# A change to a kernel

A Trainium2 kernel in raw Bass. Each change is traced through the code before it is run; then its result is given, and at the end why.

## The inputs

From the reference program:

~~~python
kernel_name = 'mk_gnn_resnorm_d4_gnn_r8_2c6a7d'
~~~

The reference program's inputs, by name, type and shape:

~~~text
x: float32 [12500, 32]
src: int32 [400000]
dst: int32 [400000]
edge_attr_2: float32 [400000, 2]
edge_attr_3: float32 [400000, 3]
edge_attr_5: float32 [400000, 5]
edge_weight: float32 [400000]
edge_weight1: float32 [400000, 1]
L0_gnn_W: float32 [6, 8, 8]
L1_gnn_weight: float32 [4, 4, 32, 32]
L2_gnn_g: float32 [32, 96]
L2_gnn_mu: float32 [3, 2]
L2_gnn_sigma: float32 [3, 2]
L2_gnn_root: float32 [32, 32]
L2_gnn_bias: float32 [32]
L3_gnn_w1: float32 [1, 64]
L3_gnn_b1: float32 [64]
L3_gnn_w2: float32 [64, 384]
L3_gnn_b2: float32 [384]
~~~

## The kernel

This version passes the check below. Parts that the changes do not touch are left out, as marked.

~~~python
import concourse.bass as bass
from concourse import mybir
from contextlib import ExitStack
import math
F32 = mybir.dt.float32
I32 = mybir.dt.int32
U32 = mybir.dt.uint32
BF16 = mybir.dt.bfloat16
ALU = mybir.AluOpType
ACT = mybir.ActivationFunctionType
AX = mybir.AxisListType
N, E = 12500, 400000
P = 128
TP = E // P
NP, NJ = 125, 100
T = 25
# ... lines 17 to 37 left out
def nth4(i, k):
    return i + 1 + k // 4
# ... lines 40 to 44 left out
    def up(self, by=1):
        self.n += by
        return self.h
    def now(self):
        return self.n
def gnn_kernel(nc, x, src, dst, ea2, ea3, ea5, ew, ew1, W0, W1, G2, MU, SG, ROOT, BIAS, w1, b1, w2, b2, out):
    ctx = ExitStack()
    with ctx:
# ... lines 53 to 58 left out
        def sem(name):
            if name not in sems:
                sems[name] = ctx.enter_context(nc.semaphore("m_" + name))
            return sems[name]
# ... lines 63 to 90 left out
        ident = sb("ident", [P, P])
# ... lines 92 to 119 left out
        psall = ctx.enter_context(nc.psum_tensor("psall", [P, 4096], F32))
        ps = [psall[:, 512 * i:512 * i + 512] for i in range(8)]
        dv = Count(sem("dv"))
        idle = sem("idle")
        idle2 = sem("idle2")
        mk = {}
        barriers = {}
        def barrier(e, name):
# ... lines 128 to 130 left out
            e.sem_inc(idle2 if name == "sync" else idle, 1)
        def held(e):
            e.sem_inc(idle, 1)
# ... lines 134 to 141 left out
        cv = Carve()
        dsti, dstf, q2 = cv(TP, I32), cv(TP), cv(TP)
        cv = Carve(17900)
# ... lines 145 to 158 left out
        cv = Carve(10350)
# ... lines 160 to 164 left out
        assert cv.at <= 15400
        TOP = ARENA - 9400
        ct = Carve(TOP)
        hi, lo = ct(TP), ct(TP)
        O = [ct(320).bitcast(BF16).rearrange("p (s b) -> p s b", s=5)[:, :, 0:125] for _ in range(5)]
        tm = ct(640).rearrange("p (s b) -> p s b", s=5)[:, :, 0:125]
        trib, ntrib, oneb = (ct(64).bitcast(BF16) for _ in range(3))
        zr = ct(640)
        h5 = hi.rearrange("p (t s) -> p s t", s=5)
        iop = ps[7][:, 256:381]
        iob = iop.unsqueeze(1).to_broadcast([P, 5, 125])
        R5s = psall[:, 0:640].rearrange("p (s b) -> p s b", s=5)[:, :, 0:125]
        swa, spos = dsti.bitcast(F32), q2
        swi = lo.bitcast(I32)
        cv = Carve()
# ... lines 180 to 187 left out
        assert cv.at <= TOP
        hv = hb_.rearrange("p (s b) -> p s b", s=5)
        cv = Carve()
        class Spread:
            pass
        S1 = Spread()
        S1.inj = [cv(32 * T) for _ in range(4)]
        S1.at = [cv(2 * T) for _ in range(4)]
        S1.si = [cv(32 * (T + 1)) for _ in range(2)]
# ... lines 197 to 207 stand in the diff
        S1.wt, S1.wl = cv(128), cv(128)
        assert cv.at <= TOP
        S1.tv = ps[7][:, 0:4 * T]
        S1.cen = ps[7][:, 200:204]
        S1.mr = psall[:, 2048:2048 + 32 * (T + 1)]
        S1.mrv = S1.mr.rearrange("p (f t) -> p f t", f=32)
        QUADS = [(4 * g, 4) for g in range(6)] + [(24, 1)]
        cv = Carve()
# ... lines 216 to 219 left out
        F1.row = [cv(T * NJ) for _ in range(2)]
# ... lines 221 to 225 left out
        assert cv.at <= ARENA
# ... lines 227 to 230 left out
        cv = Carve()
# ... lines 232 to 235 left out
        L0.at = [cv(T * 9) for _ in range(3)]
        L0.si = [cv(32 * (T + 1)) for _ in range(2)]
        L0.so = [cv(32 * (T + 1)) for _ in range(2)]
        L0.row = [cv(32 * T) for _ in range(2)]
        L0.work = cv(7 * T * 24 + T * 32)
        L0.bm = part(cv(T), 0, 1)
        assert cv.at <= 21400, cv.at
        cv = Carve(21400)
        L0.gb.append(cv(T * 128))
        L0.at.append(cv(T * 9))
        L0.idx.append(cv(T, U32))
        assert cv.at <= TOP, cv.at
        L0.s1x, L0.sn, L0.Q, L0.a0 = part(ps[6], 0, 5), part(ps[6], 125, 3), part(ps[6], 200, 9), part(ps[6], 425, 1)
        L0.siv = [a.rearrange("p (f t) -> p f t", f=32) for a in L0.si]
        L0.sov = [a.rearrange("p (f t) -> p f t", f=32) for a in L0.so]
        L0.sit = [a[:, :, 1:T + 1].rearrange("p f t -> p t f") for a in L0.siv]
        cv = Carve()
# ... lines 253 to 257 left out
        L2.si = cv(32 * (T + 1))
        L2.row = [cv(32 * T) for _ in range(B2)]
        L2.work = cv(T * 96)
        L2.siv = L2.si.rearrange("p (f t) -> p f t", f=32)
        L2.sit = L2.siv[:, :, 1:T + 1].rearrange("p f t -> p t f")
        L2.dirs, L2.at, L2.YS = cv(TB * 3), cv(TB * 2), cv(TB * 9)
# ... lines 264 to 266 left out
        L2.so = [cv(32 * (T + 1)) for _ in range(B2)]
        L2.sov = [a.rearrange("p (f t) -> p f t", f=32) for a in L2.so]
        L2.GSP = part(ps[6], 0, 3, TB)
        mr = [psall[:, 1024 * a:1024 * a + 32 * (T + 1)] for a in (1, 2)]
        mrv = [a.rearrange("p (f t) -> p f t", f=32) for a in mr]
        last_so = {0: L0.sov[0], 2: L2.sov[B2 - 1]}
        cv = Carve()
# ... lines 274 to 278 left out
        L3.ds = [cv(P * T) for _ in range(2)]
        L3.sif, L3.sof, L3.mrf = ([cv(32 * (T + 1)) for _ in range(2)] for _ in range(3))
        L3.si, L3.so, L3.mr = ([a.rearrange("p (f t) -> p f t", f=32) for a in b] for b in (L3.sif, L3.sof, L3.mrf))
        L3.sit = [a[:, :, 1:T + 1].rearrange("p f t -> p t f") for a in L3.si]
        L3.row = [cv(32 * T) for _ in range(2)]
# ... lines 284 to 293 left out
        GROUPS = [(5 * (g // 2) + 3 * (g % 2), 3 - g % 2) for g in range(10)]
# ... lines 295 to 304 left out
        def after(e):
            e.wait_ge(dv.h, dv.now())
# ... lines 307 to 365 left out
        def vector_between(e):
# ... lines 367 to 378 left out
            wt = tb[0][0]
# ... lines 380 to 402 left out
            at = [37]
# ... lines 404 to 471 left out
        def vector_runs(e):
            e.wait_ge(sem("pe_setup"), 3)
            e.tensor_scalar(mfix[:, :], ps[6][:, 128:256], dlast, None, ALU.is_equal).then_inc(dv.up(), 1)
            after(e)
            e.tensor_tensor(mfix[:, :], mfix[:, :], tri[:, :], ALU.mult).then_inc(dv.up(), 1)
        def onehot(e, n, sl):
            return e.tensor_tensor(O[sl], h5[:, :, bass.ds(n, 1)].to_broadcast([P, 5, 125]), iob, ALU.is_equal)
        def vector_starts(e):
            e.tensor_copy(hb_.rearrange("p (s b) -> p s b", s=5), R5s).then_inc(dv.up(), 1)
            after(e)
            e.tensor_reduce(tot, hv.rearrange("p s b -> p b s"), AX.X, ALU.add).then_inc(dv.up(), 1)
# ... lines 483 to 487 left out
            e.tensor_scalar(tli, tli, 7, None, ALU.arith_shift_right).then_inc(dv.up(), 1)
# ... lines 489 to 494 left out
            e.tensor_tensor(bst, cum, tls, ALU.subtract).then_inc(dv.up(), 1)
# ... lines 496 to 507 left out
            for b in range(0, 125, 25):
                after(e)
                e.tensor_tensor(
                    big.rearrange("p (t b) -> p t b", t=27), cum[0:NP, b:b + 25].unsqueeze(1).to_broadcast([NP, 27, 25]),
                    tid[0:NP].unsqueeze(2).to_broadcast([NP, 27, 25]), ALU.is_le).then_inc(dv.up(), 1)
                after(e)
                e.tensor_reduce(bst[0:NP, 0:27], big.rearrange("p (t b) -> p t b", t=27), AX.X, ALU.add).then_inc(dv.up(), 1)
# ... lines 515 to 521 left out
            e.tensor_scalar(lst[0:NP, 0:1], ps[6][0:NP, 0:1], -1.0, None, ALU.add).then_inc(dv.up(), 1)
            e.tensor_scalar(lst[0:NP, 1:2], ps[6][0:NP, 1:2], 0.0, float(5 * E), ALU.is_equal, ALU.mult).then_inc(dv.up(), 1)
            e.tensor_scalar(gof[0:NP, 3:4], ps[6][0:NP, 1:2], -1.0, ps[6][0:NP, 0:1], ALU.mult, ALU.add).then_inc(dv.up(), 1)
# ... lines 525 to 530 left out
            e.tensor_reduce(mean[0:NP, 0:1], gof[0:NP, 0:3], AX.X, ALU.add).then_inc(dv.up(), 1)
# ... lines 532 to 534 left out
            e.tensor_tensor(lst[0:NP, 0:1], lst[0:NP, 0:1], lst[0:NP, 1:2], ALU.add).then_inc(dv.up(), 1)
            after(e)
            e.memset(var[:, 0:32], float(5 * E)).then_inc(dv.up(), 1)
            after(e)
            e.tensor_scalar(var[0:NP, 0:32], io125[0:NP, 0:32], float(Q1), lst[0:NP, 0:1], ALU.mult, ALU.add).then_inc(dv.up(), 1)
            after(e)
            e.tensor_copy(endb[:, :], var[:, 0:32]).then_inc(dv.up(), 1)
# ... lines 542 to 553 stand in the diff
                if name:
# ... lines 555 to 621 stand in the diff
            prev()
            up(e.tensor_copy(pq, pi))
            prev()
            up(e.scalar_tensor_tensor(out=pa, in0=pq, scalar=float(NT1), in1=pa, op0=ALU.mult, op1=ALU.add))
            prev()
            up(e.tensor_copy(S1.adr[s4], pa), "adr")
            assert dv.n - n0 == PER1, dv.n - n0
        def vector_spread(e):
            e.memset(S1.mrv[:, :, 0:1], 0.0).then_inc(dv.up(), 1)
            e.tensor_copy(S1.cen, cst[:, 0:4]).then_inc(dv.up(), 1)
# ... lines 632 to 643 stand in the diff
        def v2_sum(c, b):
            return c * PER2 + (mk["base2"] + {0: 12, 1: 18, 2: 23, 3: 28, 4: 34}[b])
        def numbers2(k, b):
            return F1.rowv[k % 2][:, :, 5 * b:5 * b + 5, 32:33]
        def vector_rows2(e, c, i, k, b):
            if b == 0:
                e.wait_ge(sem(f"ro1_{k % 2}"), nth2(i, k) * 16)
            e.wait_ge(sem("q_y"), c * 5 + (b + 6))
            e.tensor_tensor(F1.OHv[b], numbers2(k, b).to_broadcast([P, 4, 5, NJ]),
                            iop[:, 0:NJ].unsqueeze(1).unsqueeze(1).to_broadcast([P, 4, 5, NJ]), ALU.is_equal).then_inc(dv.up(), 1)
        def vector_sums2(e, c, i, k, b):
# ... lines 655 to 659 left out
            for j in range(5):
                t = 5 * b + j
                so_far = F1.row[s2][:, NJ * t - NJ:NJ * t] if t else F1.row[1 - s2][:, NJ * T - NJ:NJ * T]
                e.wait_ge(dv.h, v2_sum(c, b) - (5 - j) if j else (v2_sum(c, b - 1) if b else v2_sum(c - 1, 4)))
                e.scalar_tensor_tensor(out=F1.row[s2][:, NJ * t:NJ * t + NJ], in0=so_far, scalar=F1.ms[s2][:, t:t + 1],
                                       in1=ps[(k + b) % 4][:, NJ * j:NJ * j + NJ], op0=ALU.mult, op1=ALU.add).then_inc(dv.up(), 1)
        def vector_chunk2(e, c, i, k):
            i_ = 0 if i is None else i
            vector_rows2(e, c, i_, k, 0)
            if i is None:
                e.wait_ge(dv.h, v2_rows(0, 0))
                e.sem_inc(dv.up(5), 5)
            else:
                vector_sums2(e, c - 1, i, k - 1, 4)
            vector_rows2(e, c, i_, k, 2 if k % 2 else 4)
            vector_sums2(e, c, i_, k, 0)
            if k % 2:
                vector_rows2(e, c, i_, k, 4)
            else:
                e.wait_ge(dv.h, v2_rows(c, 4) - 1)
                e.sem_inc(dv.up(), 1)
            for b in range(1, 4):
                vector_sums2(e, c, i_, k, b)
        def vector_fold(e):
            for a in range(2):
                e.memset(F1.row[a], 0.0).then_inc(dv.up(), 1)
# ... lines 686 to 692 left out
            e.sem_inc(dv.h, 1)
            vector_sums2(e, NC1 - 1, NC1 // 4 - 1, 4, 4)
            dv.n = v2_sum(NC1 - 1, 4)
        def vector_root(e, b):
# ... lines 697 to 699 left out
            e.tensor_tensor(to, fr, biasg[0:NP, :].unsqueeze(1).to_broadcast([NP, nj, 32]), ALU.add).then_inc(dv.up(), 1)
        def vector_table2(e, b):
            j0, nj = PARTS[b]
            after(e)
            for n in range(j0, j0 + nj):
                xrv = xr[0:NP, 32 * n:32 * n + 32]
                e.wait_ge(sem("t2_out"), n + 1)
                e.tensor_tensor(xrv, xrv, ps[n % 6][0:NP, 96:128], ALU.add).then_inc(dv.up(), 1)
# ... lines 708 to 717 left out
        def vector_chunk0(e, c, i, k):
            s, s2 = k % 4, k % 2
            tv = lambda o, w_: L0.at[s][:, o * T:(o + w_) * T].rearrange("p (t c) -> p t c", t=T)
# ... lines 721 to 835 left out
        def vector_chunk2l(e, i, k, last):
            g0 = L2.gb[k].rearrange("p (t c) -> p t c", t=T)
            c = i * B2 + k
            prev = L2.sov[(k - 1) % B2]
# ... lines 840 to 894 left out
        def vector_chunk3(e, c, i, k, first=False, last=False):
# ... lines 896 to 904 left out
            def mul(g):
                t0, n = GROUPS[g]
# ... lines 907 to 929 left out
            def red(g):
                t0, n = GROUPS[g]
# ... lines 932 to 1020 left out
        def vector_ends_of(e, layer):
            barrier(e, "vector")
            if layer != 1:
                so_ = L3.so[0] if layer == 3 else last_so[layer]
# ... lines 1025 to 1057 left out
        def vector_norm(e, layer, b):
            j0, nj = PARTS[b]
            X, A, Q = (a[0:NP, 32 * j0:32 * (j0 + nj)] for a in (xs, agg, ta))
# ... lines 1061 to 1065 left out
            if layer == 2:
# ... lines 1067 to 1069 left out
                e.tensor_tensor(X, A, xr[0:NP, 32 * j0:32 * (j0 + nj)], ALU.add).then_inc(dv.up(), 1)
            elif layer != 1:
                e.tensor_tensor(X, X, A, ALU.add).then_inc(dv.up(), 1)
            after(e)
            e.tensor_reduce(M, X3, AX.X, ALU.add).then_inc(dv.up(), 1)
# ... lines 1075 to 1077 left out
            e.tensor_tensor(X3, X3, each(M), ALU.subtract).then_inc(dv.up(), 1)
            after(e)
            e.tensor_tensor(Q, X, X, ALU.mult).then_inc(dv.up(), 1)
            after(e)
            e.tensor_reduce(V, Q3, AX.X, ALU.add).then_inc(dv.up(), 1)
# ... lines 1083 to 1125 left out
        def scalar_table(e, layer):
            _, st, xT = tb[layer]
            w = 128 if layer == 0 else 96
            def turned(g):
# ... lines 1130 to 1133 left out
                e.activation(xT[s], ps[6 + s][:, 0:NP], ACT.Copy).then_inc(sem(f"t{layer}_xT"), 1)
            turned(0)
            for g in range(25):
                if layer == 2 and g in (6, 12):
                    scalar_root(e, 1, g // 6 + 1)
                if g < 24:
                    turned(g + 1)
                for q in range(4):
                    n = 4 * g + q
                    e.wait_ge(sem(f"t{layer}_mm"), n + 1)
# ... lines 1144 to 1173 stand in the diff
            e.sem_inc(sem("p1_x"), 1)
# ... lines 1175 to 1184 stand in the diff
            e.activation(F1.ms[s2], xr[:, bass.ds(c * T, T)], ACT.Copy).then_inc(sem("q_m"), 1)
            e.wait_ge(sem(f"ro1_{s2}"), nth2(0 if i is None else i, k) * 16)
            for b in (3,) if k % 2 else (2, 3):
                e.wait_ge(sem("q_y"), c * 5 + (b + 6))
                for g in range(4):
                    for j in range(5):
                        m = e.activation(F1.OHv[b][:, g, j], io125[:, 0:NJ], ACT.Abs, scale=-1.0, bias=F1.rowv[s2][:, g, 5 * b + j, 32:33])
# ... lines 1192 to 1194 left out
            if i is not None:
                scalar_store2(e, c - 1, k - 1)
        def scalar_store2(e, c, k):
            e.wait_ge(dv.h, v2_sum(c, 4))
            e.sem_inc(idle2, 1)
            e.dma_start(fold_d.rearrange("(p t) n -> p (t n)", p=P)[:, bass.ds(c * (T * NJ), T * NJ)] if not isinstance(c, int) else
                        fold_d.rearrange("(p t) n -> p (t n)", p=P)[:, c * (T * NJ):(c + 1) * (T * NJ)], F1.row[k % 2]).then_inc(sem(f"rowd1_{k % 2}"), 16)
        def scalar_fold(e):
            for a in range(2):
                e.sem_inc(sem(f"rowd1_{a}"), 16)
# ... lines 1205 to 1212 left out
        def scalar_hidden3(e, i, k, c):
# ... lines 1214 to 1216 left out
            e.activation(L3.HS[s2][0:64], L3.ds[s2][0:64], ACT.Relu, scale=w1c[:, 0:1], bias=w1c[:, 1:2]).then_inc(sem("ac_h"), 1)
        def scalar_frames3(e, i, k):
            s2 = k % 2
            e.wait_ge(sem(f"fr3_{s2}"), nth2(i, k) * 16)
            e.activation(ps[7][:, 225 * s2:225 * s2 + 225], L3.fr[s2], ACT.Copy).then_inc(sem("ac_M"), 1)
        def scalar_split3(e, c, k):
# ... lines 1223 to 1225 left out
            e.activation(G[:, :, 0:8], L3.gb[k % 4][:, :, 0:8], ACT.Copy)
            e.activation(G[:, :, 8:16], gv[:, :, 0], ACT.Copy)
            e.activation(GE[:, :, 0, 0:8], gv[:, :, 2], ACT.Copy, scale=-1.0)
            e.activation(GE[:, :, 1, 0:8], gv[:, :, 1], ACT.Copy)
            e.activation(GE[:, :, :, 8:16], gv[:, :, 1:3], ACT.Copy).then_inc(sem("ac_G"), 1)
        def scalar_part3(e, c, k):
            e.wait_ge(dv.h, v3(c - 1, "r9"))
            e.wait_ge(sem("ac_V"), c + 1)
            e.activation(L3.si[(k - 1) % 2][:, :, 0:1], L3.so[k % 2][:, :, T:T + 1], ACT.Copy)
            e.activation(L3.sit[(k - 1) % 2][:, :, 0:8], L3.sums[(k - 1) % 2][:, :, 0:8], ACT.Copy)
        def scalar_vectors3(e, c, k):
            e.wait_ge(sem("pe_b"), c + 2)
            e.activation(L3.sit[(k - 1) % 2][:, :, 8:32], L3.rot.rearrange("p (t f) -> p t f", t=T), ACT.Copy).then_inc(sem("ac_B"), 1)
        def scalar_sums3(e, c, k):
# ... lines 1240 to 1242 left out
            e.activation(to[:, :, 0:3, 16:32], L3.vs[:, 96:192].rearrange("p (a t c) -> p a t c", a=2, t=3), ACT.Copy).then_inc(sem("ac_V"), 1)
        def scalar_row3(e, c, i, k):
            p2 = (k - 1) % 2
            e.wait_ge(dv.h, v3(c, "sc"))
            e.wait_ge(sem(f"rowd3_{p2}"), nth2(i, k - 1) * 16)
            e.activation(L3.row[p2].rearrange("p (t f) -> p t f", t=T), L3.so[p2][:, :, 1:T + 1].rearrange("p f t -> p t f"), ACT.Copy).then_inc(sem("rowc3"), 1)
            e.wait_ge(sem("rowc3"), c + 2)
            at = (c - 1) * (T * 32)
            e.dma_start(scan_d.rearrange("(p t) f -> p (t f)", p=P)[:, at:at + T * 32] if isinstance(c, int) else
                        scan_d.rearrange("(p t) f -> p (t f)", p=P)[:, bass.ds(at, T * 32)], L3.row[p2]).then_inc(sem(f"rowd3_{p2}"), 16)
        def scalar_chunk3(e, c, i, k, first=False, last=False):
# ... lines 1254 to 1292 left out
        def scalar_row0(e, c, i, k, s2):
# ... lines 1294 to 1297 left out
            at = (c - 1) * (T * 32)
# ... lines 1299 to 1315 left out
        def scalar_chunk2l(e, i, k, last):
# ... lines 1317 to 1329 left out
            at = c * (T * 32)
# ... lines 1331 to 1352 left out
        def scalar_ends_of(e, layer):
# ... lines 1354 to 1356 left out
            for b, (j0, nj) in enumerate(PARTS):
                if layer != 1 or b < 2:
                    scalar_root(e, layer, b)
                if layer == 2:
# ... lines 1361 to 1363 left out
                    e.activation(to[:, :, 8:32].rearrange("p n (j v) -> p n j v", j=3), fr[:, :, 8:32].rearrange("p n (v j) -> p n j v", j=3), ACT.Copy).then_inc(sem("t3_in"), 1)
# ... lines 1365 to 1382 left out
        def tensor_heads(e):
            e.wait_ge(dv.h, mk["heads"])
            for c in range(CB):
                m = e.matmul(ps[6][0:NP, 256:256 + NJ], ohh[:, c], ohl[:, c], start=c == 0, stop=c == CB - 1)
            m.then_inc(sem("pe_setup"), 1)
            e.wait_ge(dv.h, mk["hcum"])
            e.matmul(ps[6][0:NP, 400:401], tri[0:NP, 0:NP], hcum[0:NP, NJ - 1:NJ], start=True, stop=True).then_inc(sem("pe_setup"), 1)
        def tensor_runs(e):
            e.wait_ge(dv.h, mk["dg"])
            e.matmul(ps[6][:, 128:256], ones[:, :], dg, start=True, stop=True).then_inc(sem("pe_setup"), 1)
        def tensor_table(e, layer):
            wt, _, xT = tb[layer]
# ... lines 1395 to 1398 left out
            for g in range(25):
                s = g % 2
                for h in ((0, 1) if g == 0 else (g + 1,)):
                    if h > 1:
                        e.wait_ge(sem(f"t{layer}_xT"), h - 1)
                    if h < 25:
                        if layer == 2:
                            e.wait_ge(dv.h, mk[1, "xs", min(h // 6, 3)])
                        e.transpose(ps[6 + h % 2][:, 0:NP], xs[0:NP, 128 * h:128 * h + 128], ident[0:NP, 0:NP]).then_inc(sem(f"t{layer}_tr"), 1)
                e.wait_ge(sem(f"t{layer}_xT"), g + 1)
                for q in range(4):
# ... lines 1410 to 1415 left out
                    e.matmul(ps[n % 6][0:NP, 0:128], xT[s][32 * q:32 * q + 32], wt[32 * q:32 * q + 32], start=True, stop=True).then_inc(sem(f"t{layer}_mm"), 1)
        def both(e, lhsT, rhs, start):
            e.matmul(R5s[:, 0:4], lhsT, rhs[:, 0:4], start=start, stop=True, skip_group_check=True)
            return e.matmul(R5s[:, 4], lhsT, rhs[:, 4], start=start, stop=True, skip_group_check=True)
        def tensor_starts(e):
            e.wait_ge(dv.h, mk["starts"])
            both(e, ones[0:1, :], hv[0:1], True).then_inc(sem("rk"), 10)
# ... lines 1423 to 1472 stand in the diff
                m = both(e, oneb, O[q], False)
            m.then_inc(sem("cnt_pe"), 1)
        def tensor_chunk2(e, c, k):
            s2 = k % 2
            for b in range(5):
                if b in (0, 4) or b == 2 and k % 2:
# ... lines 1479 to 1484 left out
                for j in range(5):
                    for g in range(4):
                        m = e.matmul(ps[(k + b) % 4][32 * g:32 * g + 32, NJ * j:NJ * j + NJ], F1.rowv[s2][:, g, 5 * b + j, 0:32],
                                     F1.OHv[b][:, g, j], start=True, stop=True)
                m.then_inc(sem("q_y"), 1)
        def tensor_fold(e):
            e.sem_inc(sem("q_y"), 10)
# ... lines 1492 to 1496 left out
        def tensor_turn3(e, buf, j, name):
            for a, b in ((0, 312), (312, T * 24)):
                m = e.matmul(L3.rot[:, a:b], ident[:, :], buf[j][:, a:b], start=j == 0, stop=j == 2, skip_group_check=True)
            if j == 2:
                m.then_inc(sem(name), 1)
        def tensor_chunk3(e, c, k, first=False, last=False):
            hv_ = L3.HS[k % 2].rearrange("h (p t) -> h p t", p=P)
            def radial(g):
                t0, n = GROUPS[g]
# ... lines 1506 to 1508 left out
                for t in range(n):
                    m = e.matmul(ps[BANK[g] + t][:, 0:384], hv_[:, :, t0 + t], L3.w2v if g in ONPE else w2r[:, :], start=True, stop=True)
                m.then_inc(sem("pe_r"), 1)
            def back(q):
                if first:
# ... lines 1514 to 1518 left out
            def along(j):
                if last:
# ... lines 1521 to 1630 left out
        def gpsimd_chunk1(e, c, i, k):
            s4 = k % 4
            e.wait_ge(dv.h, v1(c, "adr"))
            held(e)
            e.wait_ge(sem("p1_lo"), c + 1)
# ... lines 1636 to 1710 left out
        def gpsimd_ends_of(e, layer):
# ... lines 1712 to 1714 left out
            if layer != 1:
                e.indirect_dma_start(frow[:, :], None, scan_d, bass.IndirectOffsetOnAxis(ap=fe[:, 0:1], axis=0)).then_inc(sem(f"frow{layer}"), 16)
                e.wait_ge(dv.h, mk[layer, "frow"])
                e.indirect_dma_start(scan_d, bass.IndirectOffsetOnAxis(ap=fe[:, 0:1], axis=0), frow[:, :], None).then_inc(sem(f"frow{layer}"), 16)
# ... lines 1719 to 1721 left out
            if layer == 1:
                for f in range(32):
                    e.indirect_dma_start(
                        agg[:, NJ * f:NJ * f + NJ], None, fold_d,
                        bass.IndirectOffsetOnAxis(ap=endb[:, f:f + 1], axis=0), bounds_check=P * Q1 - 1, oob_is_err=False).then_inc(sem("ng1"), 16)
                return
            for b, (j0, nj) in enumerate(PARTS):
                for j in range(j0, j0 + nj):
                    e.indirect_dma_start(
                        agg[:, 32 * j:32 * j + 32], None, scan_d,
                        bass.IndirectOffsetOnAxis(ap=endi[:, j:j + 1], axis=0), bounds_check=E - 1, oob_is_err=False).then_inc(sem(f"ng_{b}"), 16)
            if layer == 0:
                for b, (j0, nj) in enumerate(PARTS):
                    e.wait_ge(dv.h, mk[0, "xs", b])
                    if b == 2:
                        e.wait_ge(sem("st_x1"), 64)
                        e.indirect_dma_start(frow[:, :], None, X1_d, bass.IndirectOffsetOnAxis(ap=d0i[:, :].bitcast(U32), axis=0)).then_inc(sem("ld_d0"), 16)
                        for s in range(4):
                            e.indirect_dma_start(
                                S1.pay[s][:, 0:32], None, scan_d, bass.IndirectOffsetOnAxis(ap=fe[:, 0:1], axis=0)).then_inc(sem(f"sc{s}"), 16)
# ... lines 1742 to 1768 left out
        def sync_table(e, layer):
            wt, st, _ = tb[layer]
            if layer == 0:
                e.wait_ge(dv.h, mk["wt0"])
                for k in (0, 2):
                    e.dma_start(wt[0:8, (0 if k == 0 else 8):(8 if k == 0 else 16)], W0[k]).then_inc(sem("ld_w0"), 16)
                for j in range(3):
                    for k, o in ((1, 16), (3, 40), (5, 64)):
                        e.dma_start(wt[8 + j:8 + j + 22:3, o + j:o + j + 22:3], W0[k]).then_inc(sem("ld_w0"), 16)
                for q in range(5):
                    e.dma_start(wt[8 + q % 3:8 + q % 3 + 22:3, 88 + q:88 + q + 36:5], W0[4]).then_inc(sem("ld_w0"), 16)
                sync_loads(e)
                e.wait_ge(dv.h, mk["wt0s"])
            else:
                e.dma_start(wt[0:32, 0:96], G2).then_inc(sem("ld_w2"), 16)
                e.dma_start(wt[0:32, 96:128], ROOT).then_inc(sem("ld_w2"), 16)
                e.wait_ge(sem("ld_w2"), 32)
            for q in range(1, 4):
                e.dma_start(wt[32 * q:32 * q + 32], wt[0:32]).then_inc(sem(f"ld_wt{layer}"), 16)
# ... lines 1788 to 1790 left out
                e.wait_ge(sem(f"t{layer}_out"), 4 * g + 4)
                e.dma_start(tab.rearrange("(p j) c -> p (j c)", p=NP)[:, w * g:w * g + w], st[s][0:NP]).then_inc(sem(f"t{layer}_st{s}"), 16)
            for s in range(4):
                e.wait_ge(sem(f"t{layer}_st{s}"), 16 * (7 if s == 0 else 6))
        def sync_chunk1(e, c, k):
            s4 = k % 4
# ... lines 1797 to 1803 stand in the diff
            barrier(e, "sync")
            sync_chunk1(e, 0, 0)
            with e.Fori(0, 31) as i:
                for k in range(1, 5):
                    sync_chunk1(e, i * 4 + k, k)
        def sync_chunk2(e, c, k):
            s2 = k % 2
            e.wait_ge(sem("q_y"), c * 5 + 5)
            e.sem_inc(idle2, 1)
            e.dma_start(F1.rows[s2].rearrange("p (g w) -> p g w", g=4),
                        pay_d.rearrange("(p g q) c -> p g (q c)", p=P, g=4)[:, :, bass.ds(c * (33 * T), 33 * T)]).then_inc(sem(f"ro1_{s2}"), 16)
# ... lines 1815 to 1820 left out
        def sync_rows3(e, c, i, k):
            s = k % 4
            e.wait_ge(dv.h, v3(c - 4, "mA0"))
            e.sem_inc(idle2, 1)
            e.dma_start(L3.idx[s].bitcast(I32), src_v[:, bass.ds(c * T, T)]).then_inc(sem(f"ix3_{s}"), 16)
        def sync_attr3(e, c, k):
            s = k % 2
            e.dma_start(L3.fr[s], Y_d[:, bass.ds(c * (T * 9), T * 9)]).then_inc(sem(f"fr3_{s}"), 16)
            e.dma_start(L3.ds[s][0:64], ew_d.rearrange("(o c) -> o c", o=1)[:, bass.ds(c * (P * T), P * T)].to_broadcast([64, P * T])).then_inc(sem(f"ds3_{s}"), 16)
        def sync_edges3(e):
            with e.Fori(0, 31) as i:
                for k in range(1, 5):
# ... lines 1833 to 1835 left out
                    e.sem_inc(idle2, 1)
                    e.wait_ge(sem("ac_h"), c)
                    e.sem_inc(idle2, 1)
# ... lines 1839 to 1841 left out
        def sync_chunk0(e, c, i, k):
            s = k % 4
            e.wait_ge(dv.h, v0(c - 4, "g"))
            e.sem_inc(idle2, 1)
            e.dma_start(L0.idx[s].bitcast(I32), src_v[:, bass.ds(c * T, T)]).then_inc(sem(f"ix_{s}"), 16)
            for o, w_, a_ in ((0, 1, ew1), (1, 3, ea3), (4, 5, ea5)):
                e.dma_start(L0.at[s][:, o * T:(o + w_) * T], a_.rearrange("(p t) d -> p (t d)", p=P)[:, bass.ds(c * (T * w_), T * w_)]).then_inc(sem(f"at0_{s}"), 16)
            if i is None:
# ... lines 1850 to 1852 left out
            e.dma_start(pay_d.rearrange("(p t) c -> p (t c)", p=P)[:, bass.ds(lo_, 33 * n)], agg[:, 0:33 * n]).then_inc(sem("fill_p"), 16)
            e.dma_start(inj_d[0:E, :].rearrange("(p t) f -> p (t f)", p=P)[:, bass.ds(c * 800, 800)], agg[:, 924:1724]).then_inc(sem("fill_z"), 16)
# ... lines 1855 to 1861 left out
        def sync_attr2(e, i):
            e.dma_start(L2.at, ea2.rearrange("(p t) d -> p (t d)", p=P)[:, bass.ds(i * (TB * 2), TB * 2)]).then_inc(sem("at2"), 16)
            e.dma_start(L2.dirs, ea3.rearrange("(p t) d -> p (t d)", p=P)[:, bass.ds(i * (TB * 3), TB * 3)]).then_inc(sem("dr2"), 16)
        def sync_index2(e, i, k):
            e.dma_start(L2.idx[k].bitcast(I32), src_v[:, bass.ds(i * TB + k * T, T)]).then_inc(sem(f"ix_{k}"), 16)
        def sync_after2(e, i, k, n):
            e.wait_ge(dv.h, vl2(i, k, n))
            e.sem_inc(idle2, 1)
        def sync_edges2(e):
            barrier(e, "sync")
            e.sem_inc(sem("yst"), 16)
# ... lines 1873 to 1963 left out
~~~

## The check

Each version is built for the chip and then run in the instruction-level simulator with its race detector on. The run must end, and the outputs must be finite and agree with the reference within bounds. A version can fail by a data race, a semaphore race, a deadlock, NaN or inf, wrong values, a read of memory that it has not written, or a refusal by the build. The simulator fills memory that was never written with NaN and refuses most reads of bytes that still belong to an earlier tile. The race detector takes semaphore waits and drains, with what follows from them, as order. Queue order serves between TensorE's matmuls and transposes, except in the row-tile case below; on another engine it does not order a compute instruction's write after an earlier compute instruction's read, whatever the distance. It also counts as data races, when nothing orders them, two engines on one PSUM bank and 32-partition quadrant, reads included; two matmuls from different row tiles of one tiling mode into one bank and quadrant; and two Pool instructions in which different Q7 cores both read or both write the same 16 partitions, the cores being counted from each operand's start partition. A wait on an engine's compute instruction covers its earlier compute instructions. Most reads of SBUF or PSUM bytes last written under another tensor's name are refused, padding included.

## Change 1, to the kernel above

~~~diff
--- before.py
+++ after.py
@@ -197,11 +197,11 @@
         S1.so = [cv(32 * (T + 1)) for _ in range(2)]
         S1.siv = [a.rearrange("p (f t) -> p f t", f=32) for a in S1.si]
         S1.sov = [a.rearrange("p (f t) -> p f t", f=32) for a in S1.so]
-        S1.xb = cv(128 * T)
+        S1.xb = [cv(128 * T) for _ in range(2)]
         S1.xT = [cv(512) for _ in range(2)]
         S1.yw = [cv(512) for _ in range(2)]
         S1.tent = cv(8 * T)
-        S1.tu = cv(4 * T)
+        S1.tu = [cv(4 * T) for _ in range(2)]
         S1.pay = [cv(33 * T) for _ in range(4)]
         S1.adr = [cv(T, U32) for _ in range(4)]
         S1.pq, S1.pi, S1.pa = cv(T), cv(T, I32), cv(T)
@@ -542,12 +542,38 @@
             e.wait_ge(sem("ld_kc"), 16 * 4)
             e.tensor_tensor(xr[:, 1:Q1], kc[:, 1:Q1], kc[:, 0:Q1 - 1], ALU.is_equal).then_inc(dv.up(), 1)
             e.memset(xr[:, 0:1], 0.0).then_inc(dv.up(), 1)
-        PER1 = 41
+        PER1 = 43
         ST = {}
+        OUTERS = {"oA": (0, 8), "oB": (8, 12), "oC": (12, 20), "oD": (20, T)}
+        OUTER_OF = ("oA", "oA", "oB", "oC", "oC", "oD", "oD")
         def v1(c, name):
             return c * PER1 + (mk["base1"] + ST[name])
-        def vector_chunk1(e, c, i, k):
-            s4, s2 = k % 4, k % 2
+        def ahead1(c, name):
+            return v1(c - 1, name)
+        def vector_tent1(e, c, i, k):
+            s4 = k % 4
+            e.wait_ge(sem(f"at1_{s4}"), nth4(i, k) * 16)
+            e.wait_ge(sem("p1_b"), c * 2 + 2)
+            return e.tensor_tensor(S1.tent.rearrange("p (q m) -> p q m", m=4), S1.at[s4].unsqueeze(2).to_broadcast([P, 2 * T, 4]),
+                                   S1.cen.unsqueeze(1).to_broadcast([P, 2 * T, 4]), ALU.subtract)
+        def vector_carry1(e, k):
+            return e.tensor_copy(S1.siv[k % 2][:, :, 0:1], S1.sov[(k + 1) % 2][:, :, T:T + 1])
+        def vector_scan1(e, c, k):
+            e.wait_ge(sem("p1_si"), c + 5)
+            return e.tensor_tensor_scan(S1.so[k % 2], S1.mr, S1.si[k % 2], 0.0, ALU.mult, ALU.add)
+        def vector_outer1(e, c, k, name):
+            t0, t1 = OUTERS[name]
+            so_ = S1.sov[k % 2][:, :, 1:T + 1].rearrange("p f t -> p t f")
+            xb = S1.xb[k % 2].rearrange("p (t b f) -> p t b f", t=T, b=4)
+            tv = S1.tv.rearrange("p (t b) -> p t b", t=T)
+            e.wait_ge(sem("p1_t"), (c - 1) * 7 + 7)
+            return e.tensor_tensor(xb[:, t0:t1], so_[:, t0:t1].unsqueeze(2).to_broadcast([P, t1 - t0, 4, 32]),
+                                   tv[:, t0:t1].unsqueeze(3).to_broadcast([P, t1 - t0, 4, 32]), ALU.mult)
+        def vector_row1(e, c, q):
+            e.wait_ge(sem("rk"), c * 10 + (2 * q + 2))
+            return onehot(e, c * 5 + q, q)
+        def vector_chunk1(e, c, i, k, last):
+            s4, n = k % 4, k + 1
             n0 = dv.n
             def up(ins, name=None):
                 ins.then_inc(dv.up(), 1)
@@ -555,67 +581,74 @@
                     ST[name] = dv.n - n0
             def prev():
                 e.wait_ge(dv.h, c * PER1 + (mk["base1"] + dv.n - n0))
-            so_ = S1.sov[s2][:, :, 1:T + 1].rearrange("p f t -> p t f")
-            xb = S1.xb.rearrange("p (t b f) -> p t b f", t=T, b=4)
-            tv = S1.tv.rearrange("p (t b) -> p t b", t=T)
-            tu = S1.tu.rearrange("p (t a) -> p t a", t=T)
+            tu = S1.tu[k % 2].rearrange("p (t a) -> p t a", t=T)
             pq, pi, pa, ai = S1.pq, S1.pi, S1.pa, S1.adr[s4].bitcast(I32)
             pay = S1.pay[s4].rearrange("p (t c) -> p t c", c=33)
-            def outer(t0, t1, name):
-                up(e.tensor_tensor(xb[:, t0:t1], so_[:, t0:t1].unsqueeze(2).to_broadcast([P, t1 - t0, 4, 32]),
-                                   tv[:, t0:t1].unsqueeze(3).to_broadcast([P, t1 - t0, 4, 32]), ALU.mult), name)
-            def row(q):
-                e.wait_ge(sem("rk"), c * 10 + (2 * q + 2))
-                up(onehot(e, c * 5 + q, q), f"oh{q}")
             def rank(q):
                 e.wait_ge(sem("rk"), c * 10 + (2 * q + 11))
-                prev()
                 up(e.tensor_tensor(tm, O[q], R5s, ALU.mult), f"tm{q}")
                 prev()
                 up(e.tensor_reduce(pq[:, 5 * q:5 * q + 5].unsqueeze(2), tm, AX.X, ALU.add))
             def mix(g):
-                t0, n = QUADS[g]
+                t0, m = QUADS[g]
                 yb = (k + g) % 2
-                y = ps[2 + yb][:, 0:128 * n].rearrange("p (t o a) -> p t o a", t=n, a=4)
-                w = S1.yw[yb][:, 0:128 * n]
+                y = ps[2 + yb][:, 0:128 * m].rearrange("p (t o a) -> p t o a", t=m, a=4)
+                w = S1.yw[yb][:, 0:128 * m]
                 e.wait_ge(sem("p1_y"), c * 7 + (g + 3))
-                up(e.tensor_tensor(w.rearrange("p (t o a) -> p t o a", t=n, a=4), y,
-                                   tu[:, t0:t0 + n].unsqueeze(2).to_broadcast([P, n, 32, 4]), ALU.mult), f"mx{g}")
+                up(e.tensor_tensor(w.rearrange("p (t o a) -> p t o a", t=m, a=4), y,
+                                   tu[:, t0:t0 + m].unsqueeze(2).to_broadcast([P, m, 32, 4]), ALU.mult), f"mx{g}")
                 prev()
-                up(e.tensor_reduce(pay[:, t0:t0 + n, 0:32], w.rearrange("p (t o a) -> p t o a", t=n, a=4), AX.X, ALU.add))
-            e.wait_ge(sem(f"at1_{s4}"), nth4(0 if i is None else i, k) * 16)
-            e.wait_ge(sem("p1_b"), c * 2 + 2)
-            up(e.tensor_tensor(S1.tent.rearrange("p (q m) -> p q m", m=4), S1.at[s4].unsqueeze(2).to_broadcast([P, 2 * T, 4]),
-                               S1.cen.unsqueeze(1).to_broadcast([P, 2 * T, 4]), ALU.subtract), "tent")
-            up(e.tensor_copy(S1.siv[s2][:, :, 0:1], S1.sov[1 - s2][:, :, T:T + 1]))
-            e.wait_ge(sem("p1_si"), c + 5)
-            prev()
-            up(e.tensor_tensor_scan(S1.so[s2], S1.mr, S1.si[s2], 0.0, ALU.mult, ALU.add), "scan")
-            e.wait_ge(sem("p1_b"), c * 2 + 3)
-            e.wait_ge(sem("p1_t"), c * 7 + 7)
-            prev()
-            outer(0, 12, "oA")
-            outer(12, T, "oB")
+                up(e.tensor_reduce(pay[:, t0:t0 + m, 0:32], w.rearrange("p (t o a) -> p t o a", t=m, a=4), AX.X, ALU.add))
+            def skipped(name):
+                prev()
+                e.sem_inc(dv.up(), 1)
+                assert name is None or ST[name] == dv.n - n0
+            def outer(name):
+                if last:
+                    skipped(name)
+                    return
+                if name == "oA":
+                    e.wait_ge(dv.h, v1(c, "scan"))
+                up(vector_outer1(e, c + 1, n, name), name)
+            def row(q):
+                if last:
+                    skipped(f"oh{q}")
+                    return
+                up(vector_row1(e, c + 1, q), f"oh{q}")
+            rank(0)
+            e.wait_ge(sem("p1_b"), c * 2 + 4)
+            e.wait_ge(sem(f"sc{s4}"), i * 400 + 16)
+            mix(0)
+            if last:
+                skipped("tent")
+                skipped(None)
+                mix(1)
+                skipped("scan")
+            else:
+                up(vector_tent1(e, c + 1, i, n), "tent")
+                up(vector_carry1(e, n))
+                mix(1)
+                up(vector_scan1(e, c + 1, n), "scan")
+                e.wait_ge(sem("p1_b"), (c + 1) * 2 + 3)
             row(0)
+            rank(1)
+            outer("oA")
+            mix(2)
             row(1)
-            rank(0)
+            rank(2)
+            outer("oB")
+            mix(3)
             row(2)
-            e.wait_ge(sem("p1_b"), c * 2 + 4)
-            e.wait_ge(sem(f"sc{s4}"), (0 if i is None else i * 400) + (416 if k == 4 else 16))
-            mix(0)
-            rank(1)
+            rank(3)
+            outer("oC")
+            mix(4)
             row(3)
-            mix(1)
-            rank(2)
-            row(4)
-            mix(2)
-            rank(3)
-            mix(3)
             rank(4)
-            mix(4)
+            outer("oD")
             up(e.tensor_copy(pi, pq))
             mix(5)
             up(e.tensor_scalar(ai, pi, 7, None, ALU.arith_shift_right))
+            row(4)
             mix(6)
             up(e.tensor_scalar(pi, pi, 127, None, ALU.bitwise_and))
             up(e.tensor_copy(pa, ai))
@@ -632,12 +665,25 @@
             for a in range(2):
                 e.memset(S1.so[a], 0.0).then_inc(dv.up(), 1)
             barrier(e, "vector")
+            vector_tent1(e, 0, 0, 0).then_inc(dv.up(), 1)
+            mk["tent1"] = dv.n
+            vector_carry1(e, 0).then_inc(dv.up(), 1)
+            after(e)
+            vector_scan1(e, 0, 0).then_inc(dv.up(), 1)
+            after(e)
+            e.wait_ge(sem("p1_b"), 3)
+            for name in OUTERS:
+                vector_outer1(e, 0, 0, name).then_inc(dv.up(), 1)
+            for q in range(5):
+                vector_row1(e, 0, q).then_inc(dv.up(), 1)
+            after(e)
+            e.sem_inc(dv.up(PER1), PER1)
             mk["base1"] = dv.n
-            vector_chunk1(e, 0, None, 0)
             with e.Fori(0, 31) as i:
-                for k in range(1, 5):
-                    vector_chunk1(e, i * 4 + k, i, k)
-            dv.n = mk["base1"] + 125 * PER1
+                for k in range(4):
+                    vector_chunk1(e, i * 4 + k, i, k, False)
+            dv.n = mk["base1"] + 124 * PER1
+            vector_chunk1(e, 124, 31, 0, True)
         PER2 = 28
         def v2_rows(c, b):
             return c * PER2 + (mk["base2"] + {0: 1, 2: 7, 4: 13}[b])
@@ -1144,30 +1190,45 @@
                     if q == 0 and g > 3:
                         e.wait_ge(sem(f"t{layer}_st{g % 4}"), 16 * (g // 4))
                     e.activation(st[g % 4][0:NP, w * q:w * q + w], ps[n % 6][0:NP, 0:w], ACT.Copy).then_inc(sem(f"t{layer}_out"), 1)
-        def scalar_chunk1(e, c, i, k):
-            i_ = 0 if i is None else i
+        def scalar_inject1(e, c, i, k, first=False):
             s4, s2 = k % 4, k % 2
-            e.wait_ge(sem(f"sc{s4}"), (0 if i is None else i * 400) + (416 if k == 4 else 16))
-            e.activation(S1.pay[s4].rearrange("p (t c) -> p t c", c=33)[:, :, 32:33], lo[:, bass.ds(c * T, T)].unsqueeze(2), ACT.Copy).then_inc(sem("p1_lo"), 1)
-            e.wait_ge(sem(f"inj1_{s4}"), nth4(i_, k) * 16)
-            e.wait_ge(dv.h, v1(c - 1, "scan"))
-            if i is None:
+            e.wait_ge(sem(f"inj1_{s4}"), nth4(i, k) * 16)
+            t0 = 0
+            if first:
                 e.wait_ge(sem("ld_d0"), 16)
                 e.activation(S1.siv[0][:, :, 1:2], frow[:, :].unsqueeze(2), ACT.Copy)
-            t0 = 1 if i is None else 0
+                t0 = 1
+            else:
+                e.wait_ge(dv.h, ahead1(c - 1, "scan"))
             e.activation(S1.siv[s2][:, :, 1 + t0:T + 1].rearrange("p f t -> p t f"), S1.inj[s4][:, 32 * t0:].rearrange("p (t f) -> p t f", f=32), ACT.Copy)
             e.activation(S1.mrv[:, :, 1:T + 1], mask[:, bass.ds(c * T, T)].unsqueeze(1).to_broadcast([P, 32, T]), ACT.Copy).then_inc(sem("p1_si"), 1)
+        def scalar_tent1(e, c, k, tent):
             te = S1.tent.rearrange("p (t d m) -> p t d m", t=T, d=2)
-            e.wait_ge(dv.h, v1(c, "tent"))
+            e.wait_ge(dv.h, tent)
             e.activation(S1.tent, S1.tent, ACT.Abs).then_inc(sem("p1_a"), 1)
             e.wait_ge(sem("p1_a"), c + 1)
-            for d, o_ in ((1, S1.tv), (0, S1.tu)):
+            for d, o_ in ((1, S1.tv), (0, S1.tu[k % 2])):
                 e.activation(o_.rearrange("p (t m) -> p t m", t=T), te[:, :, d], ACT.Relu, scale=-1.0 / H3C, bias=ones[:, 0:1]).then_inc(sem("p1_b"), 1)
-            for g, (t0, n) in enumerate(QUADS):
-                xb = (k + g) % 2
-                e.wait_ge(sem("p1_t"), c * 7 + (g + 8))
-                e.wait_ge(sem("p1_y"), c * 7 + (g + 1))
-                e.activation(S1.xT[xb][:, 0:128 * n], ps[6][:, 0:128 * n], ACT.Copy).then_inc(sem("p1_x"), 1)
+        def scalar_turned1(e, c, k, g):
+            t0, n = QUADS[g]
+            xb = (k + g) % 2
+            e.wait_ge(sem("p1_t"), c * 7 + (g + 8))
+            e.wait_ge(sem("p1_y"), c * 7 + (g + 1))
+            e.activation(S1.xT[xb][:, 0:128 * n], ps[6][:, 0:128 * n], ACT.Copy).then_inc(sem("p1_x"), 1)
+        def scalar_chunk1(e, c, i, k, last):
+            s4 = k % 4
+            e.wait_ge(sem(f"sc{s4}"), i * 400 + 16)
+            e.activation(S1.pay[s4].rearrange("p (t c) -> p t c", c=33)[:, :, 32:33], lo[:, bass.ds(c * T, T)].unsqueeze(2), ACT.Copy).then_inc(sem("p1_lo"), 1)
+            if not last:
+                scalar_inject1(e, c + 1, i, k + 1)
+            scalar_turned1(e, c, k, 3)
+            if not last:
+                scalar_tent1(e, c + 1, k + 1, v1(c, "tent"))
+            for g in range(4, 7):
+                scalar_turned1(e, c, k, g)
+            if not last:
+                for g in range(3):
+                    scalar_turned1(e, c + 1, k + 1, g)
         def scalar_spread(e):
             e.sem_inc(sem("p1_b"), 2)
             e.sem_inc(sem("p1_si"), 4)
@@ -1175,10 +1236,14 @@
             e.wait_ge(sem("ld_wt1"), 64)
             e.activation(S1.wt.rearrange("p (o a) -> p o a", a=4), S1.wl.rearrange("p (a o) -> p o a", a=4), ACT.Copy).then_inc(sem("p1_w"), 1)
             barrier(e, "scalar")
-            scalar_chunk1(e, 0, None, 0)
+            scalar_inject1(e, 0, 0, 0, first=True)
+            scalar_tent1(e, 0, 0, mk["tent1"])
+            for g in range(3):
+                scalar_turned1(e, 0, 0, g)
             with e.Fori(0, 31) as i:
-                for k in range(1, 5):
-                    scalar_chunk1(e, i * 4 + k, i, k)
+                for k in range(4):
+                    scalar_chunk1(e, i * 4 + k, i, k, False)
+            scalar_chunk1(e, 124, 31, 0, True)
         def scalar_chunk2(e, c, i, k):
             s2 = k % 2
             e.wait_ge(dv.h, v2_sum(c - 2, 4))
@@ -1423,50 +1488,63 @@
             e.wait_ge(dv.h, mk["til"])
             e.matmul(ps[6][0:125, 0:1], cum[0:1, :], ones[0:1, 0:1], start=True, stop=True).then_inc(sem("pe_til"), 1)
             e.matmul(ps[6][0:125, 1:2], tls[0:1, :], ones[0:1, 0:1], start=True, stop=True).then_inc(sem("pe_til"), 1)
-        def tensor_chunk1(e, c, k):
-            def turn(g):
-                t0, n = QUADS[g]
-                e.wait_ge(dv.h, v1(c, "oA" if t0 < 12 else "oB"))
-                e.wait_ge(sem("p1_x"), c * 7 + (g + 1))
-                for t in range(n):
-                    m = e.transpose(ps[6][:, 128 * t:128 * t + 128], S1.xb[:, 128 * (t0 + t):128 * (t0 + t) + 128], ident[:, :])
-                m.then_inc(sem("p1_t"), 1)
-            def weigh(g):
-                t0, n = QUADS[g]
-                yb = (k + g) % 2
-                e.wait_ge(sem("p1_x"), c * 7 + (g + 2))
-                e.wait_ge(dv.h, v1(c, f"mx{g - 2}") if g > 1 else v1(c - 1, f"mx{g + 5}"))
-                for t in range(n):
-                    m = e.matmul(ps[2 + yb][:, 128 * t:128 * t + 128], S1.xT[yb][:, 128 * t:128 * t + 128], S1.wt, start=True, stop=True)
-                m.then_inc(sem("p1_y"), 1)
-            def before(q):
-                e.wait_ge(dv.h, v1(c, f"oh{q}"))
-                both(e, trib, O[q], False).then_inc(sem("rk"), 1)
-            def behind(q):
-                e.wait_ge(dv.h, v1(c, f"tm{q}"))
-                both(e, ntrib, O[q], False).then_inc(sem("rk"), 1)
-            turn(0)
-            before(0)
-            for g in range(4):
-                weigh(g)
-                turn(g + 1)
-                behind(g)
-                before(g + 1)
-            weigh(4)
-            turn(5)
-            behind(4)
-            weigh(5)
-            turn(6)
-            weigh(6)
+        def tensor_turn1(e, c, k, g):
+            t0, n = QUADS[g]
+            e.wait_ge(dv.h, ahead1(c, OUTER_OF[g]))
+            e.wait_ge(sem("p1_x"), c * 7 + (g + 1))
+            for t in range(n):
+                m = e.transpose(ps[6][:, 128 * t:128 * t + 128], S1.xb[k % 2][:, 128 * (t0 + t):128 * (t0 + t) + 128], ident[:, :])
+            m.then_inc(sem("p1_t"), 1)
+        def tensor_weigh1(e, c, k, g):
+            t0, n = QUADS[g]
+            yb = (k + g) % 2
+            e.wait_ge(sem("p1_x"), c * 7 + (g + 2))
+            e.wait_ge(dv.h, v1(c, f"mx{g - 2}") if g > 1 else v1(c - 1, f"mx{g + 5}"))
+            for t in range(n):
+                m = e.matmul(ps[2 + yb][:, 128 * t:128 * t + 128], S1.xT[yb][:, 128 * t:128 * t + 128], S1.wt, start=True, stop=True)
+            m.then_inc(sem("p1_y"), 1)
+        def tensor_before1(e, c, q):
+            e.wait_ge(dv.h, ahead1(c, f"oh{q}"))
+            both(e, trib, O[q], False).then_inc(sem("rk"), 1)
+        def tensor_behind1(e, c, q):
+            e.wait_ge(dv.h, v1(c, f"tm{q}"))
+            both(e, ntrib, O[q], False).then_inc(sem("rk"), 1)
+        def tensor_chunk1(e, c, k, last):
+            tensor_behind1(e, c, 0)
+            tensor_before1(e, c, 1)
+            tensor_weigh1(e, c, k, 2)
+            tensor_turn1(e, c, k, 3)
+            tensor_weigh1(e, c, k, 3)
+            tensor_turn1(e, c, k, 4)
+            for q in range(1, 4):
+                tensor_behind1(e, c, q)
+                tensor_before1(e, c, q + 1)
+                tensor_weigh1(e, c, k, q + 3)
+                if q < 3:
+                    tensor_turn1(e, c, k, q + 4)
+            if not last:
+                tensor_turn1(e, c + 1, k + 1, 0)
+            tensor_behind1(e, c, 4)
+            if not last:
+                tensor_before1(e, c + 1, 0)
+                for g in range(2):
+                    tensor_weigh1(e, c + 1, k + 1, g)
+                    tensor_turn1(e, c + 1, k + 1, g + 1)
         def tensor_spread(e):
             e.sem_inc(sem("p1_t"), 7)
             e.sem_inc(sem("p1_y"), 2)
             barrier(e, "tensor")
             e.wait_ge(sem("p1_w"), 1)
-            tensor_chunk1(e, 0, 0)
+            e.wait_ge(dv.h, mk["base1"])
+            tensor_before1(e, 0, 0)
+            tensor_turn1(e, 0, 0, 0)
+            for g in range(2):
+                tensor_weigh1(e, 0, 0, g)
+                tensor_turn1(e, 0, 0, g + 1)
             with e.Fori(0, 31) as i:
-                for k in range(1, 5):
-                    tensor_chunk1(e, i * 4 + k, k)
+                for k in range(4):
+                    tensor_chunk1(e, i * 4 + k, k, False)
+            tensor_chunk1(e, 124, 0, True)
         def tensor_chunk0(e, c):
             e.wait_ge(dv.h, v0(c, "oh"))
             for q in range(5):
@@ -1797,7 +1875,7 @@
             e.wait_ge(sem("p1_si"), c + 1)
             e.sem_inc(idle2, 1)
             e.dma_start(S1.inj[s4], inj_d[0:E, :].rearrange("(p t) f -> p (t f)", p=P)[:, bass.ds(c * (32 * T), 32 * T)]).then_inc(sem(f"inj1_{s4}"), 16)
-            e.wait_ge(dv.h, v1(c - 4, "tent"))
+            e.wait_ge(dv.h, ahead1(c - 4, "tent"))
             e.sem_inc(idle2, 1)
             e.dma_start(S1.at[s4], ea2.rearrange("(p t) d -> p (t d)", p=P)[:, bass.ds(c * (2 * T), 2 * T)]).then_inc(sem(f"at1_{s4}"), 16)
         def sync_spread(e):
~~~

### Trace

1. The hunks in order.
 - Carve: `S1.xb` and `S1.tu` become pairs.
 - Vector helpers: `PER1` goes from 41 to 43. There are four outers, `ahead1`, and separate tent, carry, scan, outer and row functions.
 - `vector_chunk1`: chunk c ranks and mixes, while tent, carry, scan, outers and rows serve c+1. `rank` loses its leading `prev()`.
 - `vector_spread`: prologue for chunk 0, a `sem_inc` of PER1, 31×4 loop chunks, and last chunk 124.
 - Scalar: split into inject, tent and turned, with the same skew.
 - Tensor: split into turn, weigh, before and behind, with the same skew.
 - Sync: the reload of `S1.at` waits on `ahead1(c - 4, "tent")`.

2. Space. S1 in words: inj 3200, at 200, si 1664, so 1664, xb 6400, xT 1024, yw 1024, tent 200, tu 200, pay 3300, adr 100, pq/pi/pa 75, wt/wl 256. The sum is 19307. `L0` carves from 21400 upward and asserts the same `TOP`, so S1 fits. Whether the shifted `S1.pay`, which Pool fills during layer 0's ends, meets live bytes depends on left-out carves.

3. Is PER1 right? Five ranks give 10 and seven mixes 14. Tent, carry and scan give 3, outers 4, rows 5. The address tail (pi, ai, pi, pa, pq, pa, adr) gives 7. The sum is 43, so the assert holds. In the last chunk the skipped items are 3 + 4 + 5 single increments, each after `prev()`, in the same slots.

4. `rk`. It starts at 10. before(c,q) brings it to 10c+2q+11 and behind(c,q) to 10c+2q+12. `rank` waits `c * 10 + (2 * q + 11)`. Row q for c+1 waits (c+1)·10+2q+2, which is behind(c,q). For c=0 the prologue rows need 2 to 10, already present. `tensor_behind1` waits `tm{q}`, so banks 0 and 1 are not written during the vector read. Closed.

5. `p1_t`, `p1_x`, `p1_y` start at 7, 1, 2. turn(c,g) reaches 7c+g+8, turned 7c+g+2, weigh 7c+g+3. turn waits on turned g-1, weigh on turned g, and mix on weigh g. The outers of chunk c wait `(c - 1) * 7 + 7` = 7c, the end of chunk c-2's turns. That is the last reader of the same `xb[k % 2]`. For c=0 the threshold is 0. Closed.

6. Bank 7 holds `tv`, `cen` and `iop`. Could scalar write `tv` while vector touches it? Scalar's Relu follows `v1(c,"tent")`. After tent, vector does carry (SBUF), mix(1) (banks 2/3) and scan (banks 4/5), then waits `p1_b` ≥ (c+1)·2+3, the `tv` increment, before row(0). The second Relu goes to SBUF `tu`. Prologue rows follow `p1_b` ≥ 3. Closed by that wait.

7. `mr` and `si`. inject(c+1) waits `ahead1(c, "scan")`, the scan of c, and brings `p1_si` to c+6. `vector_scan1(c+1)` waits for c+6. For c+1=1 the threshold v1(-1,"scan") is met only by the PER1 jump, which follows `after(e)`. Carry to scan is ordered by mix(1)'s `prev()`. Scan to oA has an explicit wait. Closed.

8. Deadlock, middle chunk c.
 - PE's behind0, before1, weigh2 and turn3 need tm0, mx0 and the earlier turned2. Scalar's turned3 then runs, and tent1 after it.
 - Vector's wait on `p1_b` follows mix(1), which needs only weigh1 from the preceding round.
 - row1 needs behind1, after weigh3 (mx1) and turn4 (turned3). row2 needs weigh4 (mx2). row3 needs weigh5 (mx3).
 - row4 needs weigh6 (mx4) and turn0 of c+1 (oA), all issued earlier on vector.
 No cycle. Chunk 124 uses `i=31, k=0`: sc0 threshold 12416, consistent with 400 per iteration.

9. Loads. nth4(i, k+1) for k=3 gives i+2 on slot 0, the load of chunk 4i+4. `S1.inj` reload waits `p1_si` ≥ c+1, which is inject(c-4). `S1.at` reload waits ahead1(c-4,"tent"), the tent of c-4. Closed.

10. Removed `prev()` in `rank`: `tm` is rewritten after the preceding reduce reads it. Ranks 0→1 have mix(0) and mix(1) between, 1→2 mix(2), 2→3 mix(3), 3→4 mix(4), each with a `prev()`. O[q]'s write is ordered through `rk`. Closed. `yw` reuse two mixes apart is covered by the middle mix's `prev()`.

11. The address tail. Before, the order was `rank(4)`, `mix(4)`, `up(e.tensor_copy(pi, pq))`. mix(4)'s inner `prev()` covered rank(4)'s reduce into `pq[:, 20:25]`. Now it reads:
 `rank(4)`, `outer("oD")`, `up(e.tensor_copy(pi, pq))`.
 rank(4) ends with the unwaited `up(e.tensor_reduce(pq[:, 5 * q:5 * q + 5]...))`; its `prev()` stands before the reduce. Does oD wait on dv? Only the name "oA" does. oD waits `p1_t` ≥ 7c+7, the turns of chunk c-1, which imply nothing about this reduce. `tensor_copy` itself has no wait. So columns 20 to 24 of `pq` are written and then read on VectorE with one outer product between and no semaphore.

12. Does queue order cover it? The Trainium skill's VectorE page says the DRAIN between Vector instructions does not make a same-engine read-after-write safe, and that a semaphore is the normal remedy. It also reports that one intervening DVE op removed the stale read in measurement, so the value may be right. The check, though, takes waits and drains as order and grants no queue order to VectorE's compute instructions. In chunk 124 the skipped oD does call `prev()`, so the hole lies in loop chunks 0 to 123.

13. Remaining tail. pi to ai has mix(5)'s `prev()`; the rewrite of pi and the read of ai have mix(6)'s; pa, pq and adr have their own. rank(0) of the next chunk writes `pq` after a `prev()` covered its reader. No second hole.

14. Weighing. Semaphore arithmetic, banks and progress close. The unguarded pair is the reduce of rank(4) and the copy of `pq`, met in the first loop chunk on every schedule. The doubt is whether the detector credits the intervening oD. The forecast is a data race on `S1.pq`.

Verdict before the run: it fails with a data race (chance of passing: 34 in 100).

### Result

The version failed with a data race.

~~~text
RaceCondition: Single-core race (core 0)
READ(s_arena) without proper synchronization with prior op WRITE(s_arena) which is DVE instruction #3962, but this READ is only synchronized with DVE instructions through #3961.
Prior Instruction I-1386 : DVE TensorReduce wait:S[m_dv]>=R[DVE_tmp_1383] out=[dt.float32@s_arena_set+18996:[[34700, 128], [1, 5]]] in=[dt.float32@s_arena_set+33150:[[34700, 128], [128, 5], [1, 125]]] op=AluOpType.add axis=AxisListType.X  update:S[m_dv]++1
Current Instruction I-1389 : DVE TensorCopy out=[dt.int32@s_arena_set+19001:[[34700, 128], [1, 25]]] in=[dt.float32@s_arena_set+18976:[[34700, 128], [1, 25]]]  update:S[m_dv]++1
~~~

## Trying a fix

Step 11 found it: the message's write at 18996, five columns wide, is rank(4)'s reduce into `pq` columns 20 to 24 (DVE #3962), and the read at 18976 is `tensor_copy(pi, pq)`. Its order reaches only #3961. A `prev()` before that copy supplies the missing wait.

~~~diff
--- before.py
+++ after.py
@@ -646,4 +646,5 @@
             rank(4)
             outer("oD")
+            prev()
             up(e.tensor_copy(pi, pq))
             mix(5)
~~~

The wait covers both the last reduce and oD before `pq` is read. It adds no increment, so `PER1` stays 43 and every threshold holds; oD needs only the turns of chunk c-1, already required before it issues, so no cycle arises. The other `tm`, `yw`, `pi` and `pa` reuses have waits. The remaining risk is a later fault hidden by this early stop, likely in left-out loads or Pool code. Chance of passing: 86 in 100.

The patched version passed the check.

The run confirms that the added `prev()` closes the race and that no second fault was hidden behind it in the check; the patched version was not run on a chip. The patch cures the fault. Its wait reaches one increment past the reduce, so in the loop chunks the copy also waits for `outer("oD")`, which is more than the fault needs. The skew, the paired buffers and `PER1` stay as the change made them.

## Why change 1 failed

The rule comes from the check's statement: semaphore waits and drains, with what follows from them, count as order, and queue order serves between TensorE's matmuls and transposes, except in the row-tile case, but not between compute instructions of another engine. A VectorE read of what an earlier VectorE instruction wrote therefore needs such a wait or drain.

Before the change, `mix(4)` stood between `rank(4)` and the copy, and its inner `prev()` covered the reduce.

On a chip (not run), the Trainium skill's VectorE page calls an unwaited read-after-write unsafe but measured that one intervening Vector instruction removes the stale read. oD intervenes, so probably only the checker objects.

The trace in hindsight. Steps 11 and 12 decided it and hold: the first found the unguarded pair, the second supplied the rule.

Recounted: `PER1` is 10 + 14 + 3 + 4 + 5 + 7 = 43; the words of step 2 sum to 19307, and the carve order puts `pq` at 19307 - 256 - 75 = 18976; the oD wait 7c + 7 is the end of the turns of chunk c-1.

The message settles the doubt of step 14: the detector gives oD no credit as order. Step 2 left open whether the shifted `S1.pay` meets live bytes, since those carves are left out; the patched version has the same layout and passed.

To carry over. When interleaved VectorE work is reordered, list for each unwaited result which later step's inner wait covered it, and check that this wait, or another wait or drain that reaches the producer, still stands between the producer and its reader; an intervening instruction alone is not order for the check.
